# A change to a kernel

A Trainium2 kernel in raw Bass. Each change is traced through the code before it is run; then its result is given, and at the end why.

## The inputs

The reference program's inputs, by name, type and shape:

~~~text
x: float32 [6250, 64]
src: int32 [206250]
dst: int32 [206250]
edge_type_8: int32 [206250]
edge_weight: float32 [206250]
L0_gnn_conv_W: float32 [4, 64, 64]
L0_gnn_conv_b: float32 [4, 64]
L0_gnn_att_W: float32 [4, 1, 128]
L0_gnn_conv_nw: float32 [4, 64]
L0_gnn_conv_nb: float32 [4, 64]
L0_gnn_hid_W: float32 [4, 64, 64]
L0_gnn_hid_b: float32 [4, 64]
L0_gnn_hid_nw: float32 [4, 64]
L0_gnn_hid_nb: float32 [4, 64]
L1_gnn_head_w: float32 [64]
L1_gnn_head_b: float32 [1]
L1_gnn_tail_w: float32 [64]
L1_gnn_tail_b: float32 [1]
L1_gnn_rel_w: float32 [8]
L2_gnn_W1_root: float32 [64, 64]
L2_gnn_W1_rel: float32 [64, 64]
L2_gnn_b1: float32 [64]
L2_gnn_W2_root: float32 [64, 64]
L2_gnn_W2_rel: float32 [64, 64]
L2_gnn_b2: float32 [64]
~~~

## The kernel

This version passes the check below. Parts that the changes do not touch are left out, as marked.

~~~python
from contextlib import ExitStack
import concourse.bass as bass
from concourse import mybir
F32 = mybir.dt.float32
BF16 = mybir.dt.bfloat16
U8 = mybir.dt.uint8
FP8 = mybir.dt.float8e4
I32 = mybir.dt.int32
U16 = mybir.dt.uint16
ALU = mybir.AluOpType
ACT = mybir.ActivationFunctionType
AX = mybir.AxisListType.X
P = 128
N = 6250
F = 64
E = 206250
NB = -(-N // P)
NP = NB * P
LAST = N - (NB - 1) * P
TT = -(-E // P)
TF = 1620
EP = P * TF
LAYERS = 4
NTYPES = 8
CH = 27
NCH = TF // CH
OR = 4
PB = 9
NBK = CH // PB
TC = 108
LO = 112
H1 = 7
H2 = 8
HI = H1 * H2
BELOW = -2.0 ** 126
MID = 40
WIN = P
KC = 64
NCHUNK = TT * P // KC
NREC = EP // KC
KCOL = -(-NREC // P)
NRB = 74
NDB = NRB // 2
UC = 8
GU = KC // UC
HC = 2 * UC
# ... lines 47 to 54 stand in the diff
CODES = 2 * -(-NDB // 8)
HALF = (NB // 2 + 1) * P
FMAX = 3.4028234e38
ONE_FP8 = 56.0
TOP = 87.0
CAP = 1.0e38
SATURATED = 6.0e37
LEAST = 1.0e-37
TINY = 1.1754944e-38
ROOF = 3.0e19
EPS = 1e-5
ALL = [(0, NB)]
PARTS = [(0, 14), (14, 28), (28, 40), (40, NB)]
BY_PART = 2 * len(PARTS) - 2
FAR = 1000000
DOWN = 2.0 ** -20
assert LO + 2 * H2 == P and LO * HI == NP and PB * HI <= 512
assert NRB * P == E // KC + N and NDB % 2 == 1 and TF % CH == 0 and TF % TC == 0 and NCH % OR == 0
def gnn(nc, x_in, src, dst, etype, eweight, conv_W, conv_b, att_W, conv_nw, conv_nb, hid_W, hid_b, hid_nw, hid_nb,
        head_w, head_b, tail_w, tail_b, rel_w, W1_root, W1_rel, b1, W2_root, W2_rel, b2, out):
    with ExitStack() as ctx:
        def sb(name, shape, dt=F32):
            return ctx.enter_context(nc.sbuf_tensor(name, shape, dt))
        def sem(name):
            return ctx.enter_context(nc.semaphore(name))
        def dram(name, shape, dt=F32):
            return nc.dram_tensor(name, shape, dt, kind="Internal").ap()
        src_pad = dram("src_pad", (EP,), I32)
        dst_pad = dram("dst_pad", (EP,), I32)
        ety_pad = dram("ety_pad", (EP,), I32)
        ew_pad = dram("ew_pad", (EP,))
        digit_rows = dram("digit_rows", (3, TF, P), U8)
        onehots = dram("onehots", (NCH, P, CH * P), U8)
        heads_d = dram("heads_d", (EP, 1))
        scans_d = dram("scans_d", (EP, 1))
        sums_d = dram("sums_d", (EP, 1))
        rowptr_d = dram("rowptr_d", (LO * HI + 16,))
        x_d = dram("x_d", (NP, F))
        rel_d = dram("rel_d", (P, TF))
        lo_d = dram("lo_d", (EP,), U8)
        hi_d = dram("hi_d", (EP,), U8)
        d16_d = dram("d16_d", (EP,), U16)
        rec_d = dram("rec_d", (NREC, 4 * KC), U8)
        adj_d = dram("adj_d", (NRB, P, NB * P), U8)
        cw_d = dram("cw_d", (2, NDB, P, 5 * P), BF16)
        pads = [(src_pad, src), (dst_pad, dst), (ety_pad, etype), (ew_pad, eweight)]
        space = sb("space", [P, 41388])
        X = sb("X", [P, NB, F])
        V = sb("V", [P, NB, F])
        arena = space[:, 0:19360]
        flats = space[:, 19360:22600].rearrange("p (a t) -> p a t", a=2)
        cont = space[:, 22600:24220]
        reset = space[:, 24220:25840]
        U = space[:, 25840:34988]
        xT = space[:, 34988:34988 + NP + WIN]
        ident = sb("ident", [P, P])
        iota_row = sb("iota_row", [P, WIN])
        iota_col = sb("iota_col", [P, 1])
        node_id = sb("node_id", [P, NB])
        ones_row = sb("ones_row", [1, P])
        starts = sb("starts", [P, NB], I32)
        ends = sb("ends", [P, NB], I32)
        heads_at = sb("heads_at", [P, HI], I32)
        table = sb("table", [P, 3, HI], BF16)
        rest = sb("rest", [P, 3, HI])
        spread = sb("spread", [P, HI])
        digit = sb("digit", [P, 1])
        is_lo = sb("is_lo", [P, 1])
        edge_of = sb("edge_of", [P, 2])
        other = sb("other", [P, 3, HI])
        gath = sb("gath", [P, NB])
        small = sb("small", [P, 6, NB])
        lastc = sb("lastc", [P, 1])
        row_a = sb("row_a", [1, P])
        row_b = sb("row_b", [1, P + 1])
        rowc = sb("rowc", [1, 4, P])
        nextc = sb("nextc", [P, 1])
        carry = sb("carry", [P, 1])
        norms = sb("norms", [P, 4, LAYERS, F])
        relw = sb("relw", [P, NTYPES])
# ... lines 135 to 158 left out
        fold = sb("fold", [P, F])
        ident_bf = sb("ident_bf", [P, P], BF16)
        VF = V[:, :, :].rearrange("p j f -> p (j f)")
# ... lines 162 to 191 left out
        A = space[:, at:at + 4 * NB * P].rearrange("p (h a s) -> p h a s", h=2, s=2 * P); at += 4 * NB * P
# ... lines 193 to 202 left out
        rowT = VF[:, 0:4 * P].rearrange("p (h x) -> p h x", h=2)
        slots2 = VF[:, 4 * P:4 * P + 4 * F].rearrange("p (h b x) -> p h b x", h=2, b=2)
        spot = VF[:, 8 * P + 4:12 * P + 4].rearrange("p (h b x) -> p h b x", h=2, b=2)
# ... lines 206 to 247 left out
        pb = [psum[:, i, :] for i in range(8)]
# ... lines 249 to 277 left out
        square_me = sem("square_me"); squared = sem("squared"); next_ready = sem("next_ready"); next_loaded = sem("next_loaded"); half_ready = sem("half_ready"); counted = sem("counted"); pe_ok = sem("pe_ok"); sp_ok = sem("sp_ok"); digits_ready = sem("digits_ready")
# ... lines 279 to 286 left out
        pair_rows = [sem("pair_rows0"), sem("pair_rows1")]; pair_psum = sem("pair_psum"); pair_step = sem("pair_step"); sums_stored = sem("sums_stored"); sums_gathered = sem("sums_gathered")
        w_kept = sem("w_kept"); codes_stored = sem("codes_stored"); w_stored = sem("w_stored"); cw_loaded = [sem("cw_loaded0"), sem("cw_loaded1")]
        hi_made = sem("hi_made"); codes_ready = sem("codes_ready"); hot_ready = sem("hot_ready")
        adj_psum = sem("adj_psum"); adj_made = sem("adj_made"); wgt_psum = sem("wgt_psum"); wgt_made = sem("wgt_made")
        mixed = sem("mixed"); rowt_ready = sem("rowt_ready"); slot_rows = sem("slot_rows"); slots_copied = sem("slots_copied")
        spot_ready = sem("spot_ready"); spotted = sem("spotted"); summed = sem("summed"); half_summed = sem("half_summed")
# ... lines 293 to 305 left out
        def _(sp):
            sp.wait_ge(padz, 2)
            for k, (pad, full) in enumerate(pads):
# ... lines 309 to 313 left out
                elif k == 3:
# ... lines 315 to 319 left out
            sp.dma_start(X[:, 0:NB - 1, :], whole).then_inc(loaded, 16)
            sp.dma_start(X[0:LAST, NB - 1, :], tail).then_inc(loaded, 16)
# ... lines 322 to 370 left out
            with sp.Fori(1, NCH // OR) as i:
                for h in range(OR):
                    sp.wait_ge(oh_made, i * OR + (h + 1 - OR))
                    sp.sem_inc(sp_ok, 1)
# ... lines 375 to 383 left out
            def pick_loads(k):
# ... lines 385 to 389 left out
                def more_loads(lo, hi):
                    with sp.Fori(lo, hi) as i:
                        for h in range(OR):
                            sp.wait_ge(pick_psum, i * OR + (k * NCH - (OR - 1 - h)))
                            sp.sem_inc(sp_ok, 1)
# ... lines 395 to 448 left out
            def store_counts(i, h, b, last=False):
                for q, (lo, hi) in enumerate(STORES):
                    sp.wait_ge(adj_made, i * (4 * GU) + ((2 * h + b + 1) * GU + (0 if last else q)))
                    sp.sem_inc(sp_ok, 1)
                    at = slice(4 * i + 2 * h + b, 4 * i + 2 * h + b + 1) if isinstance(i, int) else bass.ds(i * 4 + (2 * h + b), 1)
                    sp.dma_start(adj_d[at, :, lo * P:hi * P].rearrange("b p x -> (b p) x"),
                                 adj[:, b, lo:hi, :].rearrange("p a s -> p (a s)")).then_inc(adj_stored[b], 16)
            def pair(n, i, h, more=True):
                if n == 0:
                    store_counts(i, h, 0)
                if more:
                    sp.wait_ge(hot_ready, i * (2 * HS) + (n * NDB * HS + (h + 1) * HS))
                    sp.sem_inc(sp_ok, 1)
                    at = slice(2 * i + h + 2, 2 * i + h + 3) if isinstance(i, int) else bass.ds(i * 2 + (h + 2), 1)
                    sp.dma_start(cw[:, h, 0:codes_of[n]], cw_d[n, at, :, 0:codes_of[n]].rearrange("d p x -> (d p) x")).then_inc(cw_loaded[h], 16)
                if n == 0:
                    store_counts(i, h, 1, isinstance(i, int) and 2 * i + h == NDB - 1)
            def pairs(n):
                with sp.Fori(0, NDB // 2 - 1) as i:
# ... lines 468 to 470 left out
                pair(n, NDB // 2 - 1, 1, more=False)
                pair(n, NDB // 2, 0, more=False)
# ... lines 473 to 477 left out
            def apply_loads(n):
                for h in range(2):
                    if n == 0:
                        sp.wait_ge(adj_stored[h], 16 * len(STORES) * NDB)
                        sp.wait_ge(summed, NDB)
# ... lines 483 to 486 left out
                with sp.Fori(1, NRB // 2) as i:
                    for h in range(2):
                        sp.wait_ge(cast_act, i * 2 + (n * NRB - 1 + h))
                        sp.wait_ge(cast_dve, i * 2 + (n * NRB - 1 + h))
                        sp.sem_inc(sp_ok, 1)
                        sp.dma_start(adj8[:, h, :], adj_d[bass.ds(i * 2 + h, 1)].rearrange("b p x -> (b p) x")).then_inc(adj_loaded[h], 16)
            sp.wait_ge(x_ready, 2 * LAYERS + 3)
            sp.dma_start(x_d.rearrange("(j p) f -> p j f", p=P), X[:, :, :]).then_inc(x_stored, 16)
# ... lines 495 to 503 left out
            sp.dma_start(whole, X[:, 0:NB - 1, :]).then_inc(out_stored, 16)
            sp.dma_start(tail, X[0:LAST, NB - 1, :]).then_inc(out_stored, 16)
            sp.wait_ge(out_stored, 32)
        @block.gpsimd
        def _(pool):
# ... lines 509 to 541 left out
            def gather_chunks(out, table, each, lo=0, hi=NRB):
                for b in range(lo, hi):
                    nc.gpsimd.indirect_dma_start(out=out[:, b * each:(b + 1) * each], out_offset=None, in_=table,
                                                 in_offset=bass.IndirectOffsetOnAxis(ap=half_rec[:, b:b + 1], axis=0)).then_inc(
                                                     rec_rows if table is rec_d else weight_rows[b // 8], 16)
# ... lines 547 to 579 left out
            pool.wait_ge(summed, NDB)
# ... lines 581 to 584 left out
        def _(act):
# ... lines 586 to 594 left out
                for j in range(lo, hi, 4):
                    n = min(4, hi - j) * P
                    turned[0] += 1
                    act.wait_ge(xt_psum, turned[0])
                    nc.scalar.copy(xT[0:F, j * P:j * P + n], tb[(turned[0] - 1) % 2][0:F, 0:n]).then_inc(xt_copied, 1)
            copy_xt(0, NB)
            act.wait_ge(half_ready, 1)
            act.wait_ge(bb_copied, 4)
            for j in range(NB):
                if j >= 1:
                    act.wait_ge(counted, j)
                nc.scalar.activation(signs, base_bc, ACT.Sign, bias=gath[:, j:j + 1], scale=-1.0,
                                     accum_out=small[:, 0, j:j + 1]).then_inc(counted, 1)
            act.wait_ge(rp_copied, 1)
            nc.scalar.dma_start(rowptr_d[0:NP].rearrange("(j p) -> j p", p=P), rowbox[0:NB, 0, :]).then_inc(rp_stored, 16)
            nc.scalar.dma_start(rowptr_d[NP:NP + 1].unsqueeze(0), ones_row[0:1, 0:1]).then_inc(rp_stored, 16)
            act.wait_ge(rp_stored, 32)
            nc.scalar.dma_start(rowbox[0:NB, 1, :], rowptr_d[1:NP + 1].rearrange("(j p) -> j p", p=P)).then_inc(rp_loaded, 16)
            nc.scalar.dma_start(rowbox[0:HI, 2, 0:LO], rowptr_d[0:LO * HI].rearrange("(a p) -> a p", p=LO)).then_inc(rp_loaded, 16)
            asked = [0]
            rooted = [0]
            def square(lo, hi):
                asked[0] += 1
                act.wait_ge(square_me, asked[0])
                nc.scalar.activation(SQ[:, lo:hi, :], V[:, lo:hi, :], ACT.Square, scale=DOWN ** 0.5).then_inc(squared, 1)
            def root(lo, hi):
                rooted[0] += 1
                act.wait_ge(var_ready, rooted[0])
                nc.scalar.activation(small[:, 1, lo:hi], small[:, 0, lo:hi], ACT.Sqrt, bias=epsb[:, 0:1],
                                     scale=1.0 / F).then_inc(std_ready, 1)
            def root_all():
                square(0, NB)
                root(0, NB)
            for k in range(LAYERS):
                act.wait_ge(logit_ready, k + 1)
                nc.scalar.activation(peF, peF, ACT.Exp).then_inc(exp_ready, 1)
                if k == 1:
                    act.wait_ge(rec_rows, 16 * NRB)
                    nc.scalar.copy(lo_row.rearrange("p (b e) -> p b e", e=KC), rec_lo).then_inc(lo_rows, 1)
                    for g in range(CODES):
                        n = min(8, NDB - 8 * (g // 2)) * P
                        at = (g // 2) * 8 * P
                        act.wait_ge(code_psum, g + 1)
                        nc.scalar.copy((loT if g % 2 == 0 else hiT)[:, at:at + n], pb[g % 4].bitcast(BF16)[:, 0:n]).then_inc(code_read, 1)
                for g, part in enumerate(PARTS):
                    square(*part)
                    if g:
                        square(*PARTS[g - 1])
                    root(*part)
                    if g:
                        root(*PARTS[g - 1])
                    copy_xt(*part)
                    if g and k < LAYERS - 1:
                        copy_xt(*PARTS[g - 1])
                square(*PARTS[-1])
                root(*PARTS[-1])
                if k < LAYERS - 1:
                    copy_xt(*PARTS[-1])
            root_all()
            copy_xt(0, NB)
            act.wait_ge(logit_ready, LAYERS + 1)
            nc.scalar.activation(peF, peF, ACT.Exp).then_inc(exp_ready, 1)
            def pair(n, i, h, unit=True, mix=True, put=True):
                D = i * 2 + (n * NDB + h)
                fixed = isinstance(i, int)
                for k in range(2 * GU):
                    b, c = k // GU, (k % GU) * UC
                    if unit:
                        u = i * (4 * GU) + (n * NDB * 2 * GU + h * 2 * GU + k + 1)
                        if n == 0:
                            if k % GU == 0 and not (fixed and i == 0 and h == 0):
                                act.wait_ge(adj_stored[b], i * (32 * len(STORES)) + 16 * len(STORES) * h)
                            act.wait_ge(adj_psum, u)
                            nc.scalar.copy(adj16[:, b, :, c:c + UC],
                                           psum[:, k % 2, 0:UC * NB].rearrange("p (s a) -> p a s", a=NB)).then_inc(adj_made, 1)
                        act.wait_ge(wgt_psum, u)
                        if k == 0 and (n or not fixed or 2 * i + h > 1):
                            act.wait_ge(mixed, D - 1)
                        nc.scalar.copy(A[:, h, :, b * P:(b + 1) * P].rearrange("p a (w s) -> p w a s", w=2)[:, :, :, c:c + UC],
                                       psum[:, 2 + 2 * (k % 2):4 + 2 * (k % 2), 0:UC * NB].rearrange("p w (s a) -> p w a s", a=NB)).then_inc(wgt_made, 1)
# ... lines 675 to 681 stand in the diff
                        nc.scalar.copy(rowT[:, 1 - h, :], pb[6][:, 0:2 * P]).then_inc(rowt_ready, 1)
            def weighted_sum(n):
                pair(n, 0, 0, mix=False, put=False)
                pair(n, 0, 1, put=False)
                with act.Fori(1, NDB // 2) as i:
                    for h in range(2):
                        pair(n, i, h)
                pair(n, NDB // 2, 0)
                pair(n, NDB // 2, 1, unit=False)
                pair(n, NDB // 2 + 1, 0, unit=False, mix=False)
            act.wait_ge(scan_stored, 16 * (LAYERS + 1))
            act.wait_ge(sums_stored, 16)
            weighted_sum(0)
            root_all()
            def block_step(n, q, r, before, load=True):
                if before >= 2 or n:
                    act.wait_ge(applied, q * 4 + (n * NRB + r - 1))
                if load:
                    act.wait_ge(adj_loaded[r % 2], q * 32 + 16 * (n * (NRB // 2) + r // 2 + 1))
                    nc.scalar.copy(adjb[:, r % 2, 0:HALF], adj8[:, r % 2, 0:HALF]).then_inc(cast_act, 1)
            for n in range(2):
                if n == 0:
                    for h in range(2):
                        act.wait_ge(adj_stored[h], 16 * len(STORES) * NDB)
                copy_xt(0, NB)
                for r in range(4):
                    block_step(n, 0, r, r)
                with act.Fori(1, NRB // 4) as q:
                    for r in range(4):
                        block_step(n, q, r, 4)
                for r in range(2):
                    block_step(n, NRB // 4, r, 4)
                if n:
                    root_all()
            weighted_sum(1)
            root_all()
        @block.tensor
        def _(pe):
            pe.wait_ge(identz, 2)
            pe.wait_ge(loaded, 16 * NLOAD)
            for l in range(LAYERS):
                mm = nc.tensor.matmul(pb[4][0:F + 1, 2 * l:2 * l + 2], convw[:, l, :], attw[:, l, :], start=True, stop=True)
            for l in range(LAYERS):
                mm = nc.tensor.transpose(pb[5][0:F + 1, l * F:(l + 1) * F], hidw[:, l, :], ident[0:F, 0:F])
            for l in range(2):
                mm = nc.tensor.transpose(pb[5][0:F, (LAYERS + l) * F:(LAYERS + l + 1) * F], rootw[:, l, :], ident[0:F, 0:F])
            for l in range(2):
                mm = nc.tensor.transpose(pb[4][0:F, 128 + l * F:128 + (l + 1) * F], relsw[:, l, :], ident[0:F, 0:F])
            mm.then_inc(w_psum, 1)
            pe.wait_ge(low_ready, 1)
            for c in range(TF // TC):
                if c >= 2:
                    pe.wait_ge(low_copied, c - 1)
                nc.tensor.transpose(tb[c % 2][0:TC, 0:P], srcF[:, c * TC:(c + 1) * TC], ident[:, :]).then_inc(low_psum, 1)
            pe.wait_ge(low_copied, TF // TC)
            pe.wait_ge(rows_ready, 1)
            for g in range(4):
                nc.tensor.matmul(pb[g][:, 0:TT // 4], ones_row[0:1, :], base_f[:, g * (TT // 4):(g + 1) * (TT // 4)],
                                 start=True, stop=True).then_inc(bb_psum, 1)
            turned = [0]
            def turn(lo, hi):
                for j0 in range(lo, hi, 4):
                    turned[0] += 1
                    if turned[0] > 2:
                        pe.wait_ge(xt_copied, turned[0] - 2)
                    for j in range(j0, min(j0 + 4, hi)):
                        mm = nc.tensor.transpose(tb[(turned[0] - 1) % 2][0:F, (j - j0) * P:(j - j0 + 1) * P], X[:, j, :], ident[:, :])
                    mm.then_inc(xt_psum, 1)
                pe.wait_ge(xt_copied, turned[0])
            def transpose_x(e):
                pe.wait_ge(x_ready, e + 1 if e < 2 * LAYERS else e + 2)
                turn(0, NB)
            def blocks_in(hi):
                return HI if hi == NB else (hi * P - P) // LO + 1
            def scalars(k, lo=0, hi=NB):
                for j in range(blocks_in(lo) if lo else 0, blocks_in(hi)):
                    mm = nc.tensor.matmul(pb[5 if k else 0][:, 2 * j:2 * j + 2], xT[0:F + 1, j * LO:j * LO + P], uv[:, k, :],
                                          start=True, stop=True)
                if hi == NB:
                    mm.then_inc(pq_psum, 1)
            def part_products(k, g):
# ... lines 763 to 765 left out
                for j in range(lo, hi):
                    at = 2 * (g % 2) + (j - lo) // 8
                    mm = nc.tensor.matmul(pb[at][:, (j - lo) % 8 * F:((j - lo) % 8 + 1) * F], xT[0:F + 1, j * P:(j + 1) * P], hidT[:, k, :],
                                          start=True, stop=True)
                mm.then_inc(part_psum, 1)
            def tail_of_layer(k):
                done = 0
                for g in range(len(PARTS)):
                    if g == len(PARTS) - 1:
                        pe.wait_ge(x_ready, 2 * k + 2)
                    else:
                        done += 1
                        pe.wait_ge(part_ready, k * BY_PART + done)
                    turn(*PARTS[g])
                    part_products(k, g)
                    if g:
                        done += 1
                    if g and k < LAYERS - 1:
                        pe.wait_ge(part_ready, k * BY_PART + done)
# ... lines 785 to 790 left out
            def chunk_from(rows, h):
                for b in range(NBK):
                    for t in range(PB):
                        c = (b * PB + t) * P
                        for r in range(3):
                            mm = nc.tensor.matmul(pb[(h % 2) * NBK + b][:, t * HI:(t + 1) * HI], rows[:, h, c:c + P].bitcast(FP8),
                                                  table[:, r, :], start=(r == 0), stop=(r == 2))
                mm.then_inc(pick_psum, 1)
            def first_pick():
# ... lines 800 to 805 left out
                for phase, (lo, hi) in enumerate(PHASES):
                    with pe.Fori(lo, hi) as i:
                        for h in range(OR):
                            pe.wait_ge(oh_made, i * OR + (h + 1))
                            pe.wait_ge(pick_read, i * OR + (h - 1))
                            pe.sem_inc(pe_ok, 1)
# ... lines 812 to 823 left out
            def pick(k):
# ... lines 825 to 829 left out
                def next_chunk(i, h):
                    pe.wait_ge(oh_loaded[h], i * 16 + 16 * ((k - 1) * (NCH // OR) + 1))
                    pe.wait_ge(pick_read, i * OR + (k * NCH - 1 + h))
                    if not isinstance(i, int):
                        pe.sem_inc(pe_ok, 1)
                    chunk_from(ohr, h)
                with pe.Fori(1, MID // OR) as i:
                    for h in range(OR):
                        next_chunk(i, h)
                for h in range(2):
                    next_chunk(MID // OR, h)
                carry_row(2 * k)
                for h in range(2, OR):
                    next_chunk(MID // OR, h)
                carry_column(2 * k)
                with pe.Fori(MID // OR + 1, NCH // OR) as i:
                    for h in range(OR):
                        next_chunk(i, h)
            def carry_row(n):
                pe.wait_ge(last_ready, n + 3)
                nc.tensor.transpose(tb[0][0:1, 0:P], lastc[:, :], ident[:, :]).then_inc(row_psum, 1)
            def carry_column(n, back=0):
                pe.wait_ge(crow_ready, n + 1)
                nc.tensor.transpose(tb[1][:, 0:1], row_b[0:1, back:P + back], ident[0:1, 0:1]).then_inc(col_psum, 1)
            def carries(n, back=0):
                carry_row(n)
                carry_column(n, back)
            def products(n):
                for g in range(NMG):
                    if g >= 6:
                        pe.wait_ge(mm_read, n * NMG + g - 5)
                    for j in range(8 * g, min(8 * g + 8, NB)):
                        o = pb[g % 6][:, (j - 8 * g) * F:(j - 8 * g + 1) * F]
                        mm = nc.tensor.matmul(o, xT[:, j * P:(j + 1) * P], bothT[:, n, :], start=True, stop=True)
                    mm.then_inc(mm_psum, 1)
            def slots():
                pe.wait_ge(key_onehot, 1)
                for k in range(KCOL):
                    mm = nc.tensor.matmul(pb[5][:, 0:NRB], keylo[:, k, :], keyhi[:, k, :], start=(k == 0), stop=(k == KCOL - 1))
                mm.then_inc(key_psum, 1)
                pe.wait_ge(key_present, 1)
                nc.tensor.matmul(pb[5][:, 128:128 + NRB], upto, present, start=True, stop=True)
                nc.tensor.matmul(pb[5][:, 256:256 + NRB], every, present, start=True, stop=True).then_inc(run_psum, 1)
                pe.wait_ge(slot_ready, 1)
                nc.tensor.matmul(pb[5][:, 384:384 + NRB], ones_row[0:1, :], slot_dst[0:1, :], start=True, stop=True).then_inc(slot_psum, 1)
            def codes():
                pe.wait_ge(lo_rows, 1)
                pe.wait_ge(hi_rows, 1)
                for g in range(CODES):
                    if g >= 4:
                        pe.wait_ge(code_read, g - 3)
                    row = lo_row if g % 2 == 0 else hi_row
                    for q in range(8 * (g // 2), min(8 * (g // 2) + 8, NDB)):
                        mm = nc.tensor.transpose(pb[g % 4].bitcast(BF16)[:, (q % 8) * P:(q % 8 + 1) * P], row[:, q * P:(q + 1) * P], ident_bf[:, :])
                    mm.then_inc(code_psum, 1)
                pe.wait_ge(code_read, CODES)
            def weights():
                for q in range(NWT):
                    pe.wait_ge(weight_rows[q], 16 * (min(8 * q + 8, NRB) - 8 * q))
                    if q >= 4:
                        pe.wait_ge(wt_split, q - 3)
                    for j in range(4 * q, min(4 * q + 4, NDB)):
                        mm = nc.tensor.transpose(pb[q % 4][:, (j - 4 * q) * P:(j - 4 * q + 1) * P], wrow[:, j * P:(j + 1) * P], ident[:, :])
                    mm.then_inc(wt_psum, 1)
                pe.wait_ge(wt_split, NWT)
            pe.wait_ge(bb_copied, 4)
            transpose_x(0)
            pe.wait_ge(xt_init, 2)
            scalars(0)
            for k in range(LAYERS):
                if k == 0:
                    first_pick()
                else:
                    pick(k)
                if k == 0:
                    carries(0)
                carries(2 * k + 1)
                if k == 0:
                    slots()
                if k == 1:
                    codes()
                if k == 2:
                    weights()
                tail_of_layer(k)
            transpose_x(2 * LAYERS)
            scalars(LAYERS)
# ... lines 916 to 931 stand in the diff
                                              hi_both[:, ring, col // 2, :, col % 2], start=True, stop=True)
                    mm.then_inc(adj_psum, 1)
                if k % 2 == 0:
# ... lines 935 to 940 stand in the diff
                        for w in range(2):
                            lo, hi = KC * w, KC * w + KC
# ... lines 943 to 982 stand in the diff
            def weighted_sum(n):
                if n == 0:
                    turn_weights(0)
                    turn_weights(1)
                pair(n, 0, 0, mix=False, put=False)
                pair(n, 0, 1, put=False)
                for i in range(1, NDB // 2):
                    for h in range(2):
                        pair(n, i, h)
                pair(n, NDB // 2, 0)
                pair(n, NDB // 2, 1, unit=False)
                pair(n, NDB // 2 + 1, 0, unit=False, mix=False)
            def block_step(n, q, r, before, load=True):
                if load:
                    pe.wait_ge(cast_act, q * 4 + (n * NRB + r + 1))
                    pe.wait_ge(cast_dve, q * 4 + (n * NRB + r + 1))
                    if before >= 2 or n:
                        pe.wait_ge(row_ready, q * 4 + (n * NRB + r - 1))
                    for a in range(NB):
                        mm = nc.tensor.matmul(pb[r % 2][:, 0:3 * F].rearrange("p (k f) -> p k f", k=3), adjb[:, r % 2, a * P:(a + 1) * P],
                                              pieces[:, :, a * F:(a + 1) * F], start=(a == 0), stop=(a == NB - 1))
                    mm.then_inc(applied, 1)
                if before >= 1:
                    o = (r - 1) % 4
                    pe.wait_ge(row_ready, q * 4 + (n * NRB + r))
                    pe.wait_ge(place_ready, q * 4 + (n * NRB + r))
                    if before >= 5:
                        pe.wait_ge(merged, q * 4 + (n * NRB + r - 4))
                    nc.tensor.matmul(pb[2 + o][F:P, 0:P], rowsum[:, o % 2, :], place[:, o, :], start=True, stop=True).then_inc(placed, 1)
            def blocks(n):
                pe.wait_ge(split_ready, n + 1)
                for r in range(4):
                    block_step(n, 0, r, r)
                with pe.Fori(1, NRB // 4) as q:
                    for r in range(4):
                        block_step(n, q, r, 4 + r)
                for r in range(3):
                    block_step(n, NRB // 4, r, 5, load=r < 2)
            def acc_rows(n):
                pe.wait_ge(summed, (n + 1) * NDB)
                for g in range(NB // 7):
                    if g >= 6:
                        pe.wait_ge(at_read, n * (NB // 7) + g - 5)
                    for j in range(7):
                        mm = nc.tensor.transpose(pb[g % 6][:, j * F:(j + 1) * F], acc[0:F, (7 * g + j) * P:(7 * g + j + 1) * P],
                                                 ident[0:F, 0:F])
                    mm.then_inc(at_psum, 1)
            weighted_sum(0)
            acc_rows(0)
            for n in range(2):
                transpose_x(2 * LAYERS + 1 + n)
                blocks(n)
                pe.wait_ge(merged, (n + 1) * NRB)
                products(n)
            pe.wait_ge(x_ready, 2 * LAYERS + 5)
            weighted_sum(1)
            acc_rows(1)
        @block.vector
        def _(dve):
            count = [0]
            def link(ins):
                count[0] += 1
                ins.then_inc(link_done, 1)
                dve.wait_ge(link_done, count[0])
            nc.vector.memset(padi[:, :], 0).then_inc(padz, 1)
            nc.vector.memset(starts[:, :], FAR).then_inc(padz, 1)
            nc.vector.memset(keyd[:, :], FAR).then_inc(keyz, 1)
            nc.vector.memset(X[:, NB - 1, :], 0.0).then_inc(memz, 1)
            nc.vector.memset(prevc[:, :], -1).then_inc(memz, 1)
            nc.vector.memset(epsb[:, 0:1], EPS * DOWN).then_inc(memz, 1)
            link(nc.vector.memset(ones_row[:, :], 1.0))
            dve.wait_ge(consts, 3)
            nc.vector.tensor_scalar(ident[:, :], iota_row[:, 0:P], iota_col[:, 0:1], None, ALU.is_equal).then_inc(identz, 2)
            dve.wait_ge(loaded, 16 * NLOAD)
            nc.vector.tensor_copy(srcF, srcFi).then_inc(low_ready, 1)
            dve.wait_ge(tile_row, 16)
            nc.vector.tensor_copy(base_f, base_i).then_inc(rows_ready, 1)
            nc.vector.tensor_scalar(gath[:, :], node_id[:, :], 0.5, None, ALU.subtract).then_inc(half_ready, 1)
            link(nc.vector.tensor_copy(zF, dstFi))
            link(nc.vector.tensor_copy(prevf[:, :], prevc[:, :]))
# ... lines 1063 to 1156 left out
            def first_pick():
# ... lines 1158 to 1165 left out
                for phase, (lo, hi) in enumerate(PHASES):
                    with dve.Fori(lo, hi) as i:
# ... lines 1168 to 1199 left out
            def rmsnorm(l, which, lo, hi):
# ... lines 1201 to 1206 left out
                ins = nc.vector.tensor_tensor(X[:, lo:hi, :], v, b, ALU.add)
                ins.then_inc(x_ready if hi == NB else part_ready, 1)
            def layernorm():
# ... lines 1210 to 1214 left out
                nc.vector.tensor_tensor(X[:, :, :], V[:, :, :], bc(small[:, 3, :], 0, NB), ALU.mult).then_inc(x_ready, 1)
# ... lines 1216 to 1234 left out
            def pick(k):
                table_of(k)
                base = k * NCH
                def two_picks(i):
                    for h in range(2):
                        dve.wait_ge(pick_psum, i * 2 + (base + h + 1))
                        pick_of(slice((2 * i + h) * CH, (2 * i + h + 1) * CH) if isinstance(i, int) else bass.ds(i * (2 * CH) + h * CH, CH), h)
                with dve.Fori(0, MID // 2) as i:
# ... lines 1243 to 1249 left out
                with dve.Fori(MID // 2 + 2, NCH // 2) as i:
# ... lines 1251 to 1273 left out
            def slots():
# ... lines 1275 to 1281 left out
                link(nc.vector.tensor_tensor(fold[:, :], ident[:, 0:F], ident[:, F:P], ALU.add))
# ... lines 1283 to 1319 left out
            for k in range(LAYERS):
# ... lines 1321 to 1344 left out
                def convolved(g):
                    lo, hi = PARTS[g]
                    dve.wait_ge(ends_gathered[g], 16 * (hi - lo) * (k + 1))
                    n, r, x, v = gath[:, lo:hi], small[:, 5, lo:hi], X[:, lo:hi, :], V[:, lo:hi, :]
# ... lines 1349 to 1356 left out
                def hidden(g):
                    lo, hi = PARTS[g]
                    done = k * len(PARTS) + g + 1
                    dve.wait_ge(part_psum, done)
                    p = psum[:, 2 * (g % 2):2 * (g % 2) + 2, :].rearrange("p b x -> p (b x)")[:, 0:(hi - lo) * F].rearrange("p (j f) -> p j f", f=F)
                    nc.vector.scalar_tensor_tensor(V[:, lo:hi, :], p, 0.0, X[:, lo:hi, :], ALU.max, ALU.add).then_inc(part_read, 1)
                    dve.wait_ge(part_read, done)
# ... lines 1364 to 1375 left out
            link(nc.vector.tensor_tensor(V[:, :, :], xin, X[:, :, :], ALU.add))
# ... lines 1377 to 1397 left out
            def onehots_of_step(n, i, h, t):
                done = i * (2 * HS) + (n * NDB * HS + h * HS + t)
# ... lines 1400 to 1406 left out
                if not (isinstance(i, int) and n + i + h == 0 and t < 2):
                    dve.wait_ge(wgt_psum, i * (4 * GU) + 2 * (n * NDB * HS + h * HS + t - 1))
                nc.vector.tensor_tensor(ohhi[:, ring, :, :, :], pairs_of(cw[:, h, P + t * HC:P + (t + 1) * HC], NB), table(NB), ALU.is_equal).then_inc(hi_made, 1)
                nc.vector.tensor_tensor(ohlo[:, ring, :, :, :], pairs_of(cw[:, h, t * HC:(t + 1) * HC], P), table(P), ALU.is_equal)
                dve.wait_ge(hi_made, done + 1)
                if n == 0:
                    nc.vector.tensor_scalar(hi_both[:, ring, :, :, :], ohhi[:, ring, :, :, :], byte_of[:, 0:1], None, ALU.mult).then_inc(codes_ready, 1)
                if n == 0 and t == 0:
                    dve.wait_ge(pair_step, i * 10 + 5 * (h + 1))
# ... lines 1416 to 1418 left out
            def weights_of_pair(i, h, at):
                first = i * 10 + at
                dve.wait_ge(pair_psum, max(2, i * 2 + (at // 5 + 1)) if isinstance(i, int) else i * 2 + (at // 5 + 1))
                rest_of = w_left[:, h, 0:P]
                nc.vector.tensor_copy(rest_of, pb[6][:, (2 + h) * P:(3 + h) * P]).then_inc(pair_step, 1)
                dve.wait_ge(pair_step, first + 1)
                rest_of = rest_of.rearrange("p (t c) -> p t c", c=HC)
                parts = [cw[:, h, 2 * P:5 * P].rearrange("p (t k c) -> p t k c", k=3, c=HC)[:, :, r, :] for r in range(3)]
                nc.vector.tensor_copy(parts[0], rest_of).then_inc(pair_step, 1)
                dve.wait_ge(pair_step, first + 2)
                nc.vector.tensor_tensor(rest_of, rest_of, parts[0], ALU.subtract).then_inc(pair_step, 1)
                dve.wait_ge(pair_step, first + 3)
                nc.vector.tensor_copy(parts[1], rest_of).then_inc(pair_step, 1)
                dve.wait_ge(pair_step, first + 4)
                nc.vector.tensor_tensor(parts[2], rest_of, parts[1], ALU.subtract).then_inc(pair_step, 1)
            def pair(n, i, h, bases, unit=True, mix=True, put=True, more=True):
                D = i * 2 + (n * NDB + h)
                for t in range(HS):
                    if unit:
                        onehots_of_step(n, i, h, t)
                    if n == 0 and more and t == 0 and mix:
                        weights_of_pair(i, 1 - h, 5 * h + 5)
                    if put and t == 2:
                        dve.wait_ge(spotted, D - 1)
                        for b in range(2):
                            win = acc[0:F, bass.ds(bases[2 * h + b], P)]
                            ins = nc.vector.tensor_tensor(win, pb[7][0:F, (2 + b) * P:(3 + b) * P], win, ALU.add)
                            if b == 0:
                                ins.then_inc(half_summed, 1)
                                dve.wait_ge(half_summed, D - 1)
                            else:
                                ins.then_inc(summed, 1)
                    if mix and t == 5:
                        for b in range(2):
                            block = bass.ds(i * 4 + (2 * h - 2 + b), 1) if not isinstance(i, int) else slice(4 * i + 2 * h - 2 + b, 4 * i + 2 * h - 1 + b)
                            ins = nc.vector.tensor_scalar(spot[:, 1 - h, b, :], iota_row[:, :], slot_rel[:, block], None, ALU.is_equal)
                        ins.then_inc(spot_ready, 1)
# ... lines 1456 to 1458 left out
            def weighted_sum(n):
# ... lines 1460 to 1463 left out
                pair(n, 0, 0, None, mix=False, put=False)
                pair(n, 0, 1, None, put=False)
                with dve.Fori(1, NDB // 2) as i:
# ... lines 1467 to 1470 left out
                pair(n, NDB // 2, 0, bases, more=False)
                pair(n, NDB // 2, 1, bases, unit=False, more=False)
                bases = bases_of(NDB // 2 + 1, 2)
                pair(n, NDB // 2 + 1, 0, bases, unit=False, mix=False)
                dve.wait_ge(summed, (n + 1) * NDB)
            weighted_sum(0)
            def from_acc(n, scale):
# ... lines 1478 to 1481 left out
                for g in range(NB // 7):
# ... lines 1483 to 1487 left out
                    else:
                        nc.vector.tensor_tensor(V[:, lo:hi, :], p, X[:, lo:hi, :], ALU.add).then_inc(at_read, 1)
                dve.wait_ge(at_read, (n + 1) * (NB // 7))
                if scale:
                    link(nc.vector.tensor_tensor(V[:, :, :], V[:, :, :], X[:, :, :], ALU.add))
# ... lines 1493 to 1516 left out
            def blocks(n):
                dve.wait_ge(x_ready, 2 * LAYERS + 3 + n)
                XF = X[:, :, :].rearrange("p j f -> p (j f)")
# ... lines 1520 to 1528 left out
                with dve.Fori(1, NRB // 4) as q:
# ... lines 1530 to 1534 left out
            for u in (1, 2):
# ... lines 1536 to 1538 left out
                for g in range(NMG):
# ... lines 1540 to 1542 left out
                    x = X[:, lo:hi, :]
# ... lines 1544 to 1576 left out
~~~

## The check

Each version is built for the chip and then run in the instruction-level simulator with its race detector on. The run must end, and the outputs must be finite and agree with the reference within bounds. A version can fail by a data race, a semaphore race, a deadlock, NaN or inf, wrong values, a read of memory that it has not written, or a refusal by the build. The simulator fills memory that was never written with NaN and refuses most reads of bytes that still belong to an earlier tile.

## Change 1, to the kernel above

~~~diff
--- before.py
+++ after.py
@@ -47,8 +47,11 @@
 HS = P // HC
 PART = 4
 EVERY = PART // 4
+FIRST = 8
+SLICE = 7
+BODY = 4
 STORES = [(0, 13), (13, 25), (25, 37), (37, NB)]
-MIXED = (NB - 1) // PART * EVERY + 1
+MIXED_OF = [NB // SLICE + 1, (NB - 1) // PART * EVERY + 1]
 NWT = -(-NDB // 4)
 NOROW = 100.0
 PHASES = [(1, 5), (5, 10), (10, NCH // OR)]
@@ -675,7 +678,7 @@
                     if put and k == 0:
                         act.wait_ge(slot_rows, D - 1)
                         nc.scalar.copy(slots2[:, h, :, 0:F], pb[7][:, 0:P].rearrange("p (b x) -> p b x", b=2)).then_inc(slots_copied, 1)
-                    if mix and k == MIXED:
+                    if mix and k == MIXED_OF[n]:
                         if n or not fixed or 2 * i + h > 1:
                             act.wait_ge(slot_rows, D - 1)
                         act.wait_ge(mixed, D)
@@ -916,16 +919,21 @@
             pick(LAYERS)
             for n in range(1, 4):
                 carries(2 * LAYERS + n, back=int(n == 2))
-            def products_of_unit(n, i, h, k):
+            def products_of_unit(n, i, h, k, more=None):
                 u = i * (4 * GU) + (n * NDB * 2 * GU + h * 2 * GU + k + 1)
                 hot = i * (2 * HS) + (n * NDB * HS + h * HS + k // 2 + 1)
-                early = k if isinstance(i, int) and n + i + h == 0 else 2
+                early = k if n + i + h == 0 else 2
+                if more is not None:
+                    u = more * BODY + u
+                    hot = more * (BODY // 2) + hot
                 ring = (k // 2) % 2
                 if n == 0:
                     if k % 2 == 0:
                         pe.wait_ge(codes_ready, hot)
                     if early >= 2:
                         pe.wait_ge(adj_made, u - 2)
+                    if more is not None:
+                        pe.sem_inc(pe_ok, 1)
                     for c in range(UC):
                         col = (k % 2) * UC + c
                         mm = nc.tensor.matmul(psum[:, k % 2, c * NB:(c + 1) * NB], ohlo[:, ring, col // 2, :, col % 2],
@@ -935,6 +943,8 @@
                     pe.wait_ge(hot_ready, hot)
                 if early >= 2:
                     pe.wait_ge(wgt_made, u - 2)
+                if more is not None:
+                    pe.sem_inc(pe_ok, 1)
                 for c in range(UC):
                     col = (k % 2) * UC + c
                     for r in range(3):
@@ -943,40 +953,72 @@
                             mm = nc.tensor.matmul(psum[:, 2 + 2 * (k % 2) + w, c * NB:(c + 1) * NB], ohlo[lo:hi, ring, col // 2, :, col % 2],
                                                   ohw[lo:hi, ring, r, col // 2, :, col % 2], start=(r == 0), stop=(r == 2))
                 mm.then_inc(wgt_psum, 1)
+            def spots(n, i, h):
+                D = i * 2 + (n * NDB + h)
+                pe.wait_ge(slots_copied, D - 1)
+                pe.wait_ge(spot_ready, D - 1)
+                for b in range(2):
+                    there = pb[7][:, (2 + b) * P:(3 + b) * P]
+                    mm = nc.tensor.matmul(there[0:F, :], slots2[:, h, b, :], spot[:, h, b, :], start=True, stop=True)
+                mm.then_inc(spotted, 1)
+            def before_blocks(n, i, h):
+                D = i * 2 + (n * NDB + h)
+                if n == 0 and 2 <= D + 1 < NDB:
+                    pe.wait_ge(pair_step, 5 * (D + 1) + 1)
+                pe.wait_ge(wgt_made, i * (4 * GU) + (n * NDB * 2 * GU + h * 2 * GU))
+                if n or 2 * i + h > 1:
+                    pe.wait_ge(rowt_ready, D - 1)
+            def blocks_of_pair(h, lo, hi):
+                for a in range(lo, hi):
+                    half = F * (a % 2)
+                    mm = nc.tensor.matmul(pb[6][half:half + F, 0:2 * P], X[:, a, :], A[:, 1 - h, a, :], start=(a < 2), stop=(a >= NB - 2))
+                if hi == NB:
+                    mm.then_inc(mixed, 1)
+            def rows_of_slots(n, i, h, put):
+                D = i * 2 + (n * NDB + h)
+                pe.wait_ge(rowt_ready, D)
+                if put:
+                    pe.wait_ge(summed, D - 1)
+                for b in range(2):
+                    mm = nc.tensor.matmul(pb[7][:, b * F:(b + 1) * F], rowT[:, 1 - h, b * P:(b + 1) * P], fold[:, :], start=True, stop=True)
+                mm.then_inc(slot_rows, 1)
+            def looped_pair(n, i, h, unit=True, mix=True, put=True):
+                for k in range(FIRST):
+                    if unit:
+                        products_of_unit(n, i, h, k)
+                    if put and k == 2:
+                        spots(n, i, h)
+                    if mix and k < NB // SLICE:
+                        if k == 0:
+                            before_blocks(n, i, h)
+                        blocks_of_pair(h, k * SLICE, (k + 1) * SLICE)
+                if unit:
+                    with pe.Fori(0, (2 * GU - FIRST) // BODY) as more:
+                        for k in range(FIRST, FIRST + BODY):
+                            products_of_unit(n, i, h, k, more)
+                if mix:
+                    rows_of_slots(n, i, h, put)
+                if n == 0 and 2 * i + h + 2 < NDB:
+                    turn_weights(2 * i + h + 2)
             def pair(n, i, h, unit=True, mix=True, put=True):
-                D = i * 2 + (n * NDB + h)
+                if n == 0:
+                    looped_pair(n, i, h, unit, mix, put)
+                    return
                 for k in range(2 * GU):
                     if unit:
                         products_of_unit(n, i, h, k)
                     if put and k == 2:
-                        pe.wait_ge(slots_copied, D - 1)
-                        pe.wait_ge(spot_ready, D - 1)
-                        for b in range(2):
-                            there = pb[7][:, (2 + b) * P:(3 + b) * P]
-                            mm = nc.tensor.matmul(there[0:F, :], slots2[:, h, b, :], spot[:, h, b, :], start=True, stop=True)
-                        mm.then_inc(spotted, 1)
-                    if mix and k < MIXED:
+                        spots(n, i, h)
+                    if mix and k < MIXED_OF[n]:
                         if k == 0:
-                            if n == 0 and 2 <= D + 1 < NDB:
-                                pe.wait_ge(pair_step, 5 * (D + 1) + 1)
-                            pe.wait_ge(wgt_made, i * (4 * GU) + (n * NDB * 2 * GU + h * 2 * GU))
-                            if n or not isinstance(i, int) or 2 * i + h > 1:
-                                pe.wait_ge(rowt_ready, D - 1)
+                            before_blocks(n, i, h)
                         done = (k + 1) // EVERY * PART
-                        for a in range(done - PART, min(done, NB)) if (k + 1) % EVERY == 0 else range(done, NB) if k == MIXED - 1 else ():
-                            half = F * (a % 2)
-                            mm = nc.tensor.matmul(pb[6][half:half + F, 0:2 * P], X[:, a, :], A[:, 1 - h, a, :], start=(a < 2), stop=(a >= NB - 2))
-                        if k == MIXED - 1:
-                            mm.then_inc(mixed, 1)
-                    if mix and k == MIXED + 1:
-                        pe.wait_ge(rowt_ready, D)
-                        if put:
-                            pe.wait_ge(summed, D - 1)
-                        for b in range(2):
-                            mm = nc.tensor.matmul(pb[7][:, b * F:(b + 1) * F], rowT[:, 1 - h, b * P:(b + 1) * P], fold[:, :], start=True, stop=True)
-                        mm.then_inc(slot_rows, 1)
-                    if n == 0 and k == MIXED + 1 and D + 2 < NDB:
-                        turn_weights(D + 2)
+                        if k == MIXED_OF[n] - 1:
+                            blocks_of_pair(h, done - PART if (k + 1) % EVERY == 0 else done, NB)
+                        elif (k + 1) % EVERY == 0:
+                            blocks_of_pair(h, done - PART, done)
+                    if mix and k == MIXED_OF[n] + 1:
+                        rows_of_slots(n, i, h, put)
             def turn_weights(d):
                 pe.wait_ge(pair_rows[d % 2], 32 * (d // 2 + 1))
                 nc.tensor.transpose(pb[6][:, (2 + d % 2) * P:(3 + d % 2) * P], w_pair[:, d % 2, :], ident[:, :]).then_inc(pair_psum, 1)
~~~

### Trace

1. The diff, in order.
 - Constants: `FIRST = 8`, `SLICE = 7`, `BODY = 4`. `MIXED` becomes `MIXED_OF`.
 - ACT `pair`: the copy of `pb[6][:, 0:2P]` into `rowT` moves to `k == MIXED_OF[n]` (waits `slot_rows`, `mixed`; increments `rowt_ready`).
 - PE `products_of_unit`: new `more` register in `u` and `hot`, plus `pe.sem_inc(pe_ok, 1)` after the waits; banks 0-5, `ohlo`, `hi_both`, `ohw`.
 - PE helpers `spots` (bank 7), `before_blocks`, `blocks_of_pair` (bank 6), `rows_of_slots` (bank 7).
 - PE `looped_pair` for n = 0: eight units written out, two trips of four units, then slot rows and `turn_weights`.
 - PE `pair` for n = 1: the old order through the helpers.

2. Constants. NB = 49, NDB = 37, GU = 8, HS = 8, so a pair has 16 units. `MIXED_OF` = [49 // 7 + 1, 48 // 4 + 1] = [8, 13]; the old `MIXED` was 13. The loop runs (16 - 8) // 4 = 2 trips, k = 8..11 and then 12..15.

3. Are the loop counts right? At i = 1, h = 0, k = 8, u = 32 + 9 = 41 and `hot` = 16 + 5 = 21. The second trip gives u = 45 and hot = 23, which are what k = 12 would give written out. For k = 11 in trip 1, u = 48 and hot = 16 + 6 + 2 = 24. The last pair with units, i = 18 and h = 0, ends at u = 576 + 16 = 592 = 37 * 16. Count agrees.

4. Does a static `ring` or bank go wrong in trip 1? `ring = (k // 2) % 2` gives 0,0,1,1 for 8..11 and the same for 12..15. Banks use `k % 2`, and `(k % 2) * UC` has the same period. A body of four units is a whole number of both periods.

5. Do the waits in the loop still guard the PSUM banks? Unit u writes bank k % 2 after `adj_made` >= u - 2 and banks 2-5 after `wgt_made` >= u - 2. ACT increments both on its copies, in unit order. At k = 8, u - 2 names the copy of k = 6, the last reader of the bank. `early` is k (at least 8) for pair 0 and 2 elsewhere, so both waits are always emitted in the loop. The sequencer increment sits after the waits and before the matmuls, and signals no completion that anyone is shown waiting on. It adds 2 * 8 * 37 = 592 to `pe_ok`; `adj_stored` already reaches 2368.

6. One-hot rings: DVE at step t waits `wgt_psum` >= 2(... + t - 1), all units through step t - 2, the previous user of the ring. PE increments `wgt_psum` on the last matmul of every unit, looped or not; the Trainium skill's page on TensorE says matmuls complete in program order. This holds.

7. Does n = 0 cover every block once? k = 0..6 takes 0-6, 7-13, ..., 42-48. `hi == NB` occurs only at k = 6, so `mixed` rises once. `start=(a < 2)` marks a = 0 in partitions 0-63 and a = 1 in 64-127. The Trainium skill's PSUM page states that `first_mm` clears one bank for the quadrants written, so the halves do not clear each other. No other bank 6 write stands between k = 0 and k = 6.
 For n = 1, k = 0..11 takes 0-47, and k = 12 has done = 52, so it takes 48..49 through `blocks_of_pair(h, 48, 49)` and increments `mixed`. No earlier `done` equals 49.

8. ACT reads bank 6 at k = 8: can it come too soon or block? It waits `mixed` >= D. D = 1 gives 1, and D = 37 gives 37; second pass mixing begins at D = 38, count 38. PE increments after unit 6, before unit 8, so it never depends on ACT's k = 8 copy. ACT also waits `slot_rows` >= D - 1, which PE now raises at the end of pair D - 1. That is before unit 0 of pair D, so no cycle. It also protects `rowT[:, 1 - h]` from its previous readers.

9. Could A be overwritten while blocks read it? ACT in pair D writes `A[:, h]` after `mixed` >= D - 1, and pair D - 1 read that half. PE reads `A[:, 1 - h]` after `wgt_made` >= 32i + 16h, all earlier units. For D = 37, that is 576 + 16 = 592, the final total. Ordered.

10. Bank 6 is also read by DVE, in `weights_of_pair`. In pair D at t = 0 it waits `pair_psum` >= D + 2, which `turn_weights(D + 1)` provides at the end of pair D - 1.
 - Blocks against that read: `before_blocks` waits `pair_step` >= 5(D + 1) + 1, and DVE's copy out of the bank raises exactly that.
 - `turn_weights(D + 2)` against ACT's `rowT` read: `rows_of_slots` waited `rowt_ready` >= D just before. In pair 0 there is no mixing and no ACT read of bank 6.
 - Pair 0's turn of weights 2 against DVE's reads of weights 0 and 1: their issue lines are left out, but step 0 of pair 1 needs `pair_step` >= 10, and no `weights_of_pair` runs in pair 0 because `mix` is false. They therefore precede pair 0 on DVE, and PE's units there need `codes_ready` from afterwards. The turn is moved later than before.
 - Cycle? DVE waits at pair D, t = 0, with pair D - 1 finished on its own queue. At the end of pair D - 1 PE waits only for `rowt_ready` and `summed`, plus the row load on `pair_rows`. The load's gating line is left out; the turn order by d is unchanged.

11. Bank 7. In pair D, ACT copies columns 0:128 at k = 0 after `slot_rows` >= D - 1. `spots` writes columns 256:512 after `slots_copied` >= D - 1. DVE reads after `spotted` >= D - 1. `rows_of_slots` rewrites columns 0:128 after `summed` >= D - 1. ACT's next read follows `slot_rows` >= D. At no point do two engines hold the bank. For D = 1, `put` is false and nobody has used the bank in this pass.
 `spot[:, h]` read at k = 2 was made in pair D - 1 at t = 5; its overwrite at pair D + 1, t = 5 comes after DVE's `spotted` wait in that pair.

12. Do the pairs without units finish? D = 37: the loop is skipped, blocks run at k = 0..6, and spots at k = 2 wait `slots_copied` >= 36, raised by ACT at its k = 0. ACT's k == 8 branch is outside `if unit`, so `rowt_ready` reaches 37 and the slot rows follow. D = 38: only `spots`, waiting 37 and 37; `summed` then reaches 37 = NDB. `turn_weights` stops with d = 36, because the guard is 2i + h + 2 < 37.

13. Leaving pass 0: `acc_rows(0)` writes banks 0-5 after `summed` >= 37 and after the `wgt_made` >= 592 wait at D = 37. ACT's adjacency copies come before its weight copies, and its queue is FIFO. Bank reuse is ordered.

14. Legality: PE's `i` is a Python integer in both passes, so `n + i + h == 0` and `2 * i + h > 1` are plain tests. `more` enters only wait values, as the register does in `next_chunk`. Operands keep their shapes and partitions. Register demand of 37 short loops cannot be totalled from the printed lines.

15. Weighing: no count, bank or ring goes wrong. The riskiest new order is ACT's earlier read of bank 6 against PE's later `turn_weights`; `pe.wait_ge(rowt_ready, D)` in `rows_of_slots` closes it, and `mixed` >= D closes its start. What remains is builder behaviour over many short loops and the unseen row-load gate. The forecast is a pass.

Verdict before the run: it passes the check (chance of passing: 88 in 100).

### Result

The version passed the check.

## Why change 1 passed

A near version deadlocked:

~~~text
DeadlockException: Deadlock detected!
simulate(): machine quiescent with 29 timeline(s) still parked — deadlock:
  core 0 I-13994: parked on SemWait { wait: SyncWait { sync_type: semaphore, id: 218, ant_name: Some("pair_step"), wait_mode: sem_ge_imm, wait_value: Some(11), wait_reg: None }, receive_overhead_ns: 12 }
  core 0 I-3140: parked on SemWait { wait: SyncWait { sync_type: semaphore, id: 217, ant_name: Some("pair_psum"), wait_mode: sem_ge_imm, wait_value: Some(3), wait_reg: None }, receive_overhead_ns: 8 }
[cut]
~~~

From that version to this one:

~~~diff
--- before.py
+++ after.py
@@ -999,5 +999,5 @@
                 if mix:
                     rows_of_slots(n, i, h, put)
-                if n == 0 and mix and 2 * i + h + 2 < NDB:
+                if n == 0 and 2 * i + h + 2 < NDB:
                     turn_weights(2 * i + h + 2)
             def pair(n, i, h, unit=True, mix=True, put=True):
~~~

The easiest place to break was the transpose of weights 2, which has to leave pair 0, the pair called with `mix=False`. In `looped_pair`, `if n == 0 and 2 * i + h + 2 < NDB:` does not test `mix`, so pair 0 issues `turn_weights(2)` and `pair_psum` goes from 2 to 3. The kernel before the change kept its `turn_weights(D + 2)` outside the `mix` tests too.

In pair 1, DVE calls `weights_of_pair(0, 0, 10)` and waits for `pair_psum` >= max(2, 10 // 5 + 1) = 3. Its first copy raises `pair_step` to 11, which PE awaits in `before_blocks`: 5 * (1 + 1) + 1 = 11.

The near version added `mix` to the guard. Pair 0 then skips the transpose, and the next one stands at the end of PE's pair 1, behind the wait for 11. The message shows both waits, `pair_step` at 11 and `pair_psum` at 3. The rule comes from the code: a transpose issued two pairs ahead must also leave the pair that mixes nothing.

The rest holds by count. Two trips of four units preserve `ring` and bank parity, `u` ends at 592, and `rowt_ready` >= D precedes the later transpose into bank 6.

The trace in hindsight. The forecast was right. Step 10 decided it: DVE in pair D needs `pair_psum` >= D + 2 from the end of pair D - 1, and PE's blocks need 5(D + 1) + 1. For D = 1 these are the 3 and 11 of the near version's message. It named pair 0's turn of weights 2, though it did not point out that the guard must ignore `mix`. The recounted values 592, 2368, 24 and 48 agree with the code. Step 10 left open the load behind `pair_rows`, and step 14 the registers for 37 short loops; the pass settles these for the build and simulator, while a chip run is not run.

To carry over. When a pipelined loop body is split into helpers, check for the first pair, whose flags switch work off, that operations issued for a later pair are still emitted, and count the later pair's waits against them.
